# A change to a kernel

A Trainium2 kernel in raw Bass. Each change is traced through the code before it is run; then its result is given, and at the end why.

## The inputs

From the reference program:

~~~python
kernel_name = 'mk_decoder_preln_d1_seqx_r8_77fd4f'
~~~

The reference program's inputs, by name, type and shape:

~~~text
x: float32 [8, 128, 128]
ctx_1024: float32 [8, 128, 128]
mask_Bx1xSxS2_bk1: bool [8, 1, 128, 128]
L0_attn_Wq_w: float32 [128, 128]
L0_attn_Wq_b: float32 [128]
L0_attn_Wk_w: float32 [128, 128]
L0_attn_Wk_b: float32 [128]
L0_attn_Wv_w: float32 [128, 128]
L0_attn_Wv_b: float32 [128]
L0_attn_convq_w: float32 [128, 128, 3]
L0_attn_convq_b: float32 [128]
L0_attn_convk_w: float32 [128, 128, 3]
L0_attn_convk_b: float32 [128]
L0_attn_qproj_w: float32 [128, 256]
L0_attn_qproj_b: float32 [128]
L0_attn_kproj_w: float32 [128, 256]
L0_attn_kproj_b: float32 [128]
L0_attn_tau1_w: float32 [256, 1, 3]
L0_attn_tau1_b: float32 [256]
L0_attn_tau2_w: float32 [16, 256, 1]
L0_attn_tau2_b: float32 [16]
L0_attn_del1_w: float32 [256, 1, 3]
L0_attn_del1_b: float32 [256]
L0_attn_del2_w: float32 [16, 256, 1]
L0_attn_del2_b: float32 [16]
L0_attn_out_w: float32 [128, 128]
L0_attn_out_b: float32 [128]
L0_xattn_Wq: float32 [128, 128]
L0_xattn_bq: float32 [128]
L0_xattn_Wk: float32 [128, 128]
L0_xattn_bk: float32 [128]
L0_xattn_Wv: float32 [128, 128]
L0_xattn_bv: float32 [128]
L0_xattn_Wo: float32 [128, 128]
L0_xattn_bo: float32 [128]
L0_ffn_router_w: float32 [64, 128]
L0_ffn_e_bias: float32 [64]
L0_ffn_Wg: float32 [64, 128, 64]
L0_ffn_Wu: float32 [64, 128, 64]
L0_ffn_Wd: float32 [64, 64, 128]
L0_ffn_SWg: float32 [128, 128]
L0_ffn_SWu: float32 [128, 128]
L0_ffn_SWd: float32 [128, 128]
~~~

## The kernel

This version passes the check below. Parts that the changes do not touch are left out, as marked.

~~~python
from contextlib import ExitStack
import concourse.bass as bass
from concourse import mybir
F32 = mybir.dt.float32
F32R = mybir.dt.float32r
F16 = mybir.dt.float16
BF16 = mybir.dt.bfloat16
I32 = mybir.dt.int32
U8 = mybir.dt.uint8
ALU = mybir.AluOpType
ACT = mybir.ActivationFunctionType
AX = mybir.AxisListType
P = 128
B = 8
T = B * P
H, DK = 16, 8
G = 4
J = H // G
HALF = T // 2
E, I = 64, 64
PAIRS = E * I // P
GE = 8
TOP_GROUPS, TOP_K = 4, 8
ROUTE_SCALE = 2.5
# ... lines 25 to 36 stand in the diff
PACK_A = dict(ident=P, woT=P, ones_rows=1, wqT=P, wkT=P, wvT=P, cq=3 * P, ck=3 * P, qp1T=P, qp2T=P, kp1T=P, kp2T=P,
              tau1=6, tau1b=2, del1=6, del1b=2, tau2T=32, del2T=32,
              bq=1, bk=1, cqb=1, ckb=1, qpb=1, kpb=1, tau2b=1, bv=P, bo=P, del2b=H)
PACK_B = dict(wq=P, wk=P, wv=P, wo=P, bq=1, bk=1, bv=P, bo=P, routerT=E, e_bias=E)
# ... lines 41 to 46 left out
def decoder_layer(nc, x, ctxT, mask, pack_a, pack_b, w3, outT):
    cols_a, n_a = columns(PACK_A)
    cols_b, n_b = columns(PACK_B)
    with ExitStack() as ctx:
        def sb(name, shape, dt=F32):
            return ctx.enter_context(nc.sbuf_tensor(name, shape, dt))
        def sem(name):
            return ctx.enter_context(nc.semaphore(name))
        bank = [ctx.enter_context(nc.psum_tensor(f"bank{i}", [P, 512], F32)) for i in range(8)]
        kept = cols_a["ones_rows"][1]
        pa = sb("pa", [P, max(n_a, kept + E * I // 2)])
# ... lines 58 to 61 left out
        ring = sb("ring", [P, RING, 3, P])
        xres = sb("xres", [P, B, P])
        xnT = sb("xnT", [P, B, P + 2])
        qin = sb("qin", [P, B, P + 2])
        kin = sb("kin", [P, B, P + 2])
        two = sb("two", [P, 2, B, P])
        ctxs = two[:, 0, :, :]
        xn = two[:, 1, :, :]
        masku = sb("masku", [P, B, P], U8)
        maskb = sb("maskb", [P, B, P], BF16)
        identb = sb("identb", [P, P], BF16)
        identr = sb("identr", [P, P], F32R)
        warm = sb("warm", [P, 1])
# ... lines 75 to 81 stand in the diff
        probs = conv[:, :, :, :].rearrange("p a b t -> p (a b t)").rearrange("p (i j t) -> p i j t", i=8, j=J)
        tau2r = sb("tau2r", [P, 2, H, DK])
# ... lines 84 to 88 left out
        khl = [sb(f"khl{n}", [P, 2, B, P], F32R) for n in range(2)]
        pick = sb("pick", [P, 4, G, P], F32R)
        qst = sb("qst", [P, G, B, P], F32R)
        kst = [sb(f"kst{n}", [P, G, B, P], F32R) for n in range(2)]
        kbd = sb("kbd", [P, 2, G, J, P], F32R)
        qbd = sb("qbd", [P, 2, G, J, P], F32R)
# ... lines 95 to 101 stand in the diff
        xhl = khl[1][:, :, :, :].rearrange("p a b t -> p a (b t)")
        flat_tau, flat_q = (t[:, :, :].rearrange("p b t -> p (b t)") for t in (tauT, qc))
        flat_k = kin[:, :, :].rearrange("p b t -> p (b t)")
        HB, HE = B // 2, B // 2 * E
        sc = flat_tau[:, 0:2 * HE].rearrange("p (b e) -> p b e", b=B)
        masked, replaced = (flat_tau[:, HE * i:HE * i + HE].rearrange("p (b e) -> p b e", b=HB) for i in (2, 3))
        gcmp = flat_q[:, 0:3 * HE].rearrange("p (i b g f) -> p i b g f", i=3, b=HB, g=GE)
        coef = flat_q[:, 3 * HE:4 * HE].rearrange("p (b e) -> p b e", b=HB)
# ... lines 110 to 123 stand in the diff
        outs = qc[:, :, :].rearrange("p (c b) t -> p c (b t)", c=2)
        hhi = qbd[:, 0, :, :, :].rearrange("p g j t -> p g (j t)")
        hlo = qbd[:, 1, :, :, :].rearrange("p g j t -> p g (j t)")
        ld_x, ld_a, ld_b, ld_ctx, ld_mask = (sem(f"ld_{n}") for n in ("x", "a", "b", "ctx", "mask"))
        ld_w = [sem(f"ld_w{i}") for i in range(RING)]
        dve_step = sem("dve_step")
# ... lines 130 to 132 left out
        xn_ready = sem("xn_ready")
# ... lines 134 to 175 left out
        scores_ready = sem("scores_ready")
        coef_ready = sem("coef_ready")
        coefT_done = sem("coefT_done")
        coefT_ready = sem("coefT_ready")
        xhi_ready = sem("xhi_ready")
        xlo_ready = sem("xlo_ready")
        x3T_ready = sem("x3T_ready")
        whigu_ready = sem("whigu_ready")
        wlogu_ready = sem("wlogu_ready")
        whid_ready = sem("whid_ready")
        wlod_ready = sem("wlod_ready")
        rows_ready = sem("rows_ready")
        ones_ready = sem("ones_ready")
        sel_ready = sem("sel_ready")
        bank4_zeroed = sem("bank4_zeroed")
        values_scaled = sem("values_scaled")
        coefb_done = sem("coefb_done")
        gate_done = sem("gate_done")
        up_done = sem("up_done")
        silu_done = sem("silu_done")
        gu_done = sem("gu_done")
        h_done = sem("h_done")
        hhi_ready = sem("hhi_ready")
        hlo_ready = sem("hlo_ready")
        down_done = sem("down_done")
# ... lines 201 to 205 left out
            def link(ins):
                ins.then_inc(step, 1)
                count[0] += 1
                eng.wait_ge(step, count[0])
            return link, count
        def normalise(eng, link, n, lo, hi, fused):
            v, y, a, vh = (nwt[:, i, lo:hi] for i in range(4))
            eng.wait_ge(stats_ready, B * n + hi)
            link(eng.tensor_scalar(v, mv[:, lo:hi, 1], EPS, None, ALU.add))
            link(eng.tensor_scalar(vh, v, -0.5, None, ALU.mult))
            link(eng.tensor_scalar(y.bitcast(I32), v.bitcast(I32), -0.5, RSQRT_MAGIC, ALU.mult, ALU.add))
            for _ in range(3):
                link(eng.tensor_tensor(a, vh, y, ALU.mult))
                link(eng.tensor_tensor(a, a, y, ALU.mult))
                if fused:
                    link(eng.scalar_tensor_tensor(out=y, in0=a, scalar=1.5, in1=y, op0=ALU.add, op1=ALU.mult))
                else:
                    link(eng.tensor_scalar(a, a, 1.5, None, ALU.add))
                    link(eng.tensor_tensor(y, y, a, ALU.mult))
            if n > 0:
                eng.wait_ge(xT_done, 2 * n - 1 + lo // 4)
            for b in range(lo, hi):
                eng.tensor_scalar(xn[:, b, :], xres[:, b, :], mv[:, b, 0:1], nwt[:, 1, b:b + 1],
                                  ALU.subtract, ALU.mult).then_inc(xn_ready, 1)
        def add_bias(eng, bias, lo, hi, done):
            eng.wait_ge(xn_ready, done)
            eng.tensor_tensor(xres[:, lo:hi, :], xres[:, lo:hi, :],
                              bias.unsqueeze(1).broadcast_to([P, hi - lo, P]), ALU.add).then_inc(bias_added, 1)
        def wait(eng, signal, value):
            if not isinstance(value, int) or value > 0:
                eng.wait_ge(signal, value)
# ... lines 237 to 252 stand in the diff
            sp.dma_start(pa[:, 0:n_a], pack_a).then_inc(ld_a, 16)
            sp.dma_start(ctxs[:, :, :], ctxT.rearrange("p (b t) -> p b t", b=B)).then_inc(ld_ctx, 16)
            sp.dma_start(pb[:, :], pack_b).then_inc(ld_b, 16)
            sp.dma_start(masku[:, :, :], mask.rearrange("b q k -> q b k")).then_inc(ld_mask, 16)
            w3v = w3.rearrange("p (n m c) -> p n m c", m=3, c=P)
            for pair in range(RING):
                sp.dma_start(ring[:, pair, :, :], w3v[:, pair, :, :]).then_inc(ld_w[pair], 16)
            sp.wait_ge(rows_ready, 3)
            for s in range(1, STEPS):
                n, b = s // B, s % B
                sp.wait_ge(kst_ready, G * (2 * n + b // 4 + 1))
                wait(sp, scored, G * (s - 1))
# ... lines 265 to 280 stand in the diff
            sp.wait_ge(stored, 32)
        @block.tensor
        def _(pe):
# ... lines 284 to 287 left out
            def turn_inputs(n, c, out):
                for b in range(4 * c, 4 * c + 4):
                    pe.wait_ge(xn_ready, B * n + b + 1)
                    last = pe.transpose(out[:, P * (b % 4):P * (b % 4) + P], xn[:, b, :], ident)
                last.then_inc(xT_done, 1)
# ... lines 293 to 313 left out
            for c in range(2):
                for k in range(3):
                    last = mm(bank[5 + c][:, :], foldq[:, k, :], half(qin, c, k), k == 0, k == 2)
# ... lines 317 to 319 left out
            for c in range(2):
                for r in range(2):
                    last = mm(bank[3 + c][:, :], tau2r[:, r, :, :], conv[:, r, 4 * c:4 * c + 4, :], r == 0, r == 1)
                last.then_inc(tau_done, 1)
            pe.wait_ge(in_copied, 4)
            for c in range(2):
                for k in range(3):
                    last = mm(bank[7 - 7 * c][:, :], foldk[:, k, :], half(kin, c, k), k == 0, k == 2)
# ... lines 328 to 330 left out
            def values(n, c, out):
                for b in range(4 * c, 4 * c + 4):
                    last = mm(out[:, P * (b % 4):P * (b % 4) + P], xnT[:, b, 1:1 + P] if n == 0 else ctxs[:, b, :],
# ... lines 334 to 348 left out
            for b in range(B):
                for r in range(2):
                    last = mm(bank[3][:, H * b:H * b + H], conv[:, 2 + r, b, :], pa[:, d0 + H * r:d0 + H * r + H],
# ... lines 352 to 426 left out
            def turn_on(s):
                pe.wait_ge(normed, s + 1)
                pe.transpose(bank[6][:, 0:P], on[:, :, :].rearrange("p h d -> p (h d)"), ident)\
                    .then_inc(on_turned, 1)
            def project(s):
                pe.wait_ge(on_copied, s + 1)
                mm(bank[6][:, P:2 * P], onT[:, :], A("woT") if s < B else Bw("wo")).then_inc(projected, 1)
# ... lines 434 to 448 left out
            def router_scores(c, out):
                pe.wait_ge(x3T_ready, c + 1)
                for b in range(4 * c, 4 * c + 4):
                    last = mm(out[:, E * (b % 4):E * (b % 4) + E], xnT[:, b, 1:1 + P], pb[:, r0:r1])
                last.then_inc(logits_done, 1)
# ... lines 454 to 463 left out
            for s in range(STEPS + 1):
# ... lines 465 to 531 left out
                    second_inputs(inputs)
                if s == STEPS - 2:
# ... lines 534 to 608 stand in the diff
            def half(t, c, shift=0):
                return t[:, 4 * c:4 * c + 4, shift:shift + P]
            def four(b):
                return bank[b][:, :].rearrange("p (b t) -> p b t", b=4)
            def copy_inputs(n, c, b):
                act.wait_ge(xT_done, 2 * n + c + 1)
                act.activation(half(xnT, c, 1), four(b), ACT.Copy).then_inc(xT_copied, 1)
# ... lines 616 to 619 left out
            def first_taps(n, w, bias):
                for r in range(2):
                    w0, b0 = cols_a[w][0] + 3 * r, cols_a[bias][0] + r
                    act.activation(conv[:, 2 * n + r, :, :], xnT[:, :, 0:P], ACT.Identity,
                                   bias=pa[:, b0:b0 + 1], scale=pa[:, w0:w0 + 1]).then_inc(conv_part, 1)
            def gelu(n):
                for r in range(2):
                    act.wait_ge(conv_done, 2 * n + r + 1)
                    act.activation(conv[:, 2 * n + r, :, :], conv[:, 2 * n + r, :, :], ACT.Gelu).then_inc(gelu_done, 1)
            def biased(dst, n, bias, banks):
                for c in range(2):
                    act.wait_ge(in_done, 2 * n + c + 1)
                    act.activation(half(dst, c, 1), four(banks[c]), ACT.Identity, bias=A(bias)).then_inc(in_copied, 1)
# ... lines 633 to 666 left out
            for j in range(2):
                r = slice(32 * j, 32 * j + 32)
                last = act.activation(kbd[r, 0, :, j, :], kst[0][r, :, 0, :].bitcast(F32), ACT.Copy)
# ... lines 670 to 680 left out
            def copy_on(s):
                act.wait_ge(on_turned, s + 1)
                wait(act, projected, s)
                act.activation(onT[:, :], bank[6][:, 0:P], ACT.Copy).then_inc(on_copied, 1)
            def exponential(s, g):
                i = G * s + g
                act.wait_ge(scoredT, i + 1)
                wait(act, pv_done, i - 7)
                act.activation(probs[:, i % 8, :, :].rearrange("p j t -> p (j t)"), bank[2 + i % 2][:, :],
                               ACT.Exp, scale=SCALE).then_inc(exped, 1)
            def queries_with_max(s):
                act.wait_ge(max_turned, s + 1)
                wait(act, scoredT, G * (s - 1))
                for j in range(2):
                    r = slice(32 * j, 32 * j + 32)
                    last = act.activation(qbd[r, s % 2, :, j, :], bank[5][r, :].rearrange("p (g t) -> p g t", g=G),
                                          ACT.Copy)
                last.then_inc(qbd_high, 1)
            def expert_inputs(c, b):
                act.wait_ge(xT_done, 4 + c + 1)
                act.activation(half(xnT, c, 1), four(b), ACT.Copy).then_inc(x3T_ready, 1)
                act.activation(xhl[:, 0, HALF * c:HALF * c + HALF].rearrange("p (b t) -> p b t", b=4),
# ... lines 703 to 713 stand in the diff
            def later_stacked(what, n, c, g):
                if what == "q":
                    act.wait_ge(q_stacked, G * c + g + 1)
                    act.activation(half(qst[:, g, :, :], c), four(7), ACT.Copy).then_inc(qst_ready, 1)
                elif what == "k":
                    stacked_keys(n, c, g)
            for s in range(STEPS + 1):
                inputs, making = {6: 0, 10: 1}.get(s), {7: 0, 11: 1}.get(s)
                more = [lambda e=e: later_stacked(*e) for e in AT_STEP.get(s, [])]
                if s < STEPS:
# ... lines 724 to 726 left out
                if making is not None:
                    act.wait_ge(q_done, 3 + making)
                    act.activation(half(qhl[:, 0, :, :], making), four(7), ACT.Identity, bias=Bw("bq"))\
# ... lines 730 to 741 left out
                if s < STEPS:
# ... lines 743 to 745 left out
                if s < STEPS:
# ... lines 747 to 751 left out
                if s == STEPS - 2:
                    expert_inputs(0, 7)
# ... lines 754 to 792 stand in the diff
            link, steps = chain(dve, dve_step)
            def stats_of(b):
# ... lines 795 to 798 left out
            def four(b):
                return bank[b][:, :].rearrange("p (b t) -> p b t", b=4)
            dve.wait_ge(ld_x, 16)
            for b in range(B):
                dve.bn_stats(stats[:, b, :], xres[:, b, :]).then_inc(dve_step, 1)
            steps[0] += B
            dve.wait_ge(dve_step, steps[0])
            for b in range(B):
                dve.bn_aggr(mv[:, b, :], stats[:, b, :]).then_inc(stats_ready, 1)
            normalise(dve, link, 0, 0, B, True)
            dve.wait_ge(ld_a, 16)
            t0 = cols_a["tau2T"][0]
            dve.tensor_copy(tau2r[:, :, :, :].rearrange("p r h d -> p (r h) d"),
                            pa[:, t0:t0 + 2 * H].unsqueeze(2).broadcast_to([P, 2 * H, DK])).then_inc(const_ready, 1)
# ... lines 813 to 830 left out
            for m, at in ((0, S_HI), (0, S_LO), (1, S_MID), (2, S_HI), (2, S_MID), (3, S_LO)):
                rows = pick[:, m, :, :].rearrange("p g r -> p (g r)").rearrange("p (h r) -> p h r", h=H)
                dve.wait_ge(rows_ready, 3)
                last = dve.tensor_copy(rows[:, :, at:at + DK], ident.rearrange("p (h d) -> p h d", h=H))
# ... lines 835 to 839 left out
            def values(n, c, bias, b0):
                dve.wait_ge(v_done, 2 * n + c + 1)
                for b in range(4 * c, 4 * c + 4):
                    last = dve.tensor_tensor(
# ... lines 844 to 872 left out
            for j in range(2, J):
                r = slice(32 * j, 32 * j + 32)
                last = dve.tensor_copy(kbd[r, 0, :, j, :], kst[0][r, :, 0, :].bitcast(F32))
# ... lines 876 to 882 left out
            def split_max(s):
                dve.wait_ge(maxed, G * s + G)
                wait(dve, max_turned, s)
                cols = negmax[:, :, :].rearrange("p g (j c) -> p g j c", j=J)
                link(dve.tensor_copy(cols[:, :, :, 0:1].bitcast(F32R), rawmax[:, s % 2, :, :].unsqueeze(3)))
                dve.tensor_tensor(cols[:, :, :, 1:2], rawmax[:, s % 2, :, :].unsqueeze(3), cols[:, :, :, 0:1],
                                  ALU.subtract).then_inc(max_split, 1)
            def queries_with_max(s):
                dve.wait_ge(max_turned, s + 1)
                wait(dve, scoredT, G * (s - 1))
                for j in range(2, J):
                    r = slice(32 * j, 32 * j + 32)
                    last = dve.tensor_copy(qbd[r, s % 2, :, j, :], bank[5][r, :].rearrange("p (g t) -> p g t", g=G))
                last.then_inc(qbd_ready, 1)
            def norm(s):
                dve.wait_ge(o_turned, s + 1)
                o = bank[6][:, :].rearrange("p (h c) -> p h c", h=H)
                link(dve.reciprocal(rec[:, :].unsqueeze(2), o[:, :, DK:DK + 1]))
                wait(dve, on_turned, s)
                dve.tensor_tensor(on[:, :, :], o[:, :, 0:DK], rec[:, :].unsqueeze(2).broadcast_to([P, H, DK]),
                                  ALU.mult).then_inc(normed, 1)
            def add_residual(s):
                b = s % B
                dve.wait_ge(projected, s + 1)
                dve.wait_ge(bias_added, 1 if s < B else 2 + b // 4)
# ... lines 908 to 930 stand in the diff
                taken[0] += n
                return flat_k[:, taken[0] - n:taken[0]]
            pairs = lambda w: scratch(NG * w).rearrange("p (n e) -> p n e", e=w)
# ... lines 934 to 978 stand in the diff
                dve.wait_ge(dve_step, steps[0])
                for b in range(HB):
# ... lines 981 to 996 stand in the diff
                dve.wait_ge(q_stacked, G * (2 + c) + g + 1)
                dve.tensor_copy(half(qst[:, g, :, :], c), four(5)).then_inc(qst_odd, 1)
# ... lines 999 to 1001 left out
            dve.tensor_tensor(edelta[:, :, :], bank[3][:, 0:B * H].rearrange("p (b h) -> p b h", b=B),
                              A("del2b").unsqueeze(1).broadcast_to([P, B, H]), ALU.add).then_inc(delta_sum, 1)
# ... lines 1004 to 1011 left out
            for s in range(STEPS + 1):
                ahead = s + 1 < STEPS
# ... lines 1014 to 1024 left out
                if ahead and not early:
                    c = 0 if s == 7 else 1
                    dve.wait_ge(qhi_ready, 3 + c)
                    dve.scalar_tensor_tensor(out=half(qhl[:, 1, :, :], c), in0=four(7), scalar=Bw("bq"),
                                             in1=half(qhl[:, 0, :, :], c).bitcast(F32), op0=ALU.add,
                                             op1=ALU.subtract).then_inc(qlo_ready, 1)
# ... lines 1031 to 1035 left out
                elif ahead:
                    second_stacked(c, 1)
                    maximum(s + 1, 0)
# ... lines 1039 to 1045 stand in the diff
                    maximum(s + 1, 2)
# ... lines 1047 to 1079 stand in the diff
                pool.memset(t[:, :, 0:1], 0.0).then_inc(pads_ready, 1)
                pool.memset(t[:, :, P + 1:P + 2], 0.0).then_inc(pads_ready, 1)
            pool.memset(kbd[:, :, :, :, :].bitcast(F32), 0.0).then_inc(rows_ready, 1)
            pool.memset(pick[:, :, :, :].bitcast(F32), 0.0).then_inc(rows_ready, 1)
            for v in vs:
# ... lines 1085 to 1089 left out
            for g in range(1, GE):
# ... lines 1091 to 1094 left out
            pool.tensor_scalar(maskb[:, :, :], masku[:, :, :], MASKED, None, ALU.mult).then_inc(mask_ready, 1)
            link, steps = chain(pool, pool_step)
            pool.wait_ge(delta_ready, 2)
            pool.wait_ge(v_copied, 2)
            v0 = vs[0][:, :, :, :].rearrange("p b h d -> p (b h) d")
            pool.tensor_tensor(v0, v0, edelta[:, :, :].rearrange("p b h -> p (b h)").unsqueeze(2)
                               .broadcast_to([P, B * H, DK + 1]), ALU.mult).then_inc(values_scaled, 1)
# ... lines 1102 to 1104 left out
            link(pool.tensor_tensor(i2[:, :], ident[:, 0:E], ident[:, E:2 * E], ALU.add))
            pool.tensor_copy(sel[:, :, :], i2[:, :].unsqueeze(2).broadcast_to([P, E, I])).then_inc(sel_ready, 1)
            pool.wait_ge(ld_b, 16)
# ... lines 1108 to 1126 stand in the diff
    import concourse.bacc as bacc
    from concourse.bass_utils import run_bass_kernel_spmd
# ... lines 1129 to 1133 left out
    row = lambda v: np.broadcast_to(v.reshape(1, -1), (P, v.size))
    taps = lambda w: w.transpose(0, 2, 1).reshape(P, 3 * P)
    second = lambda w: w.reshape(H, P, 2).transpose(1, 2, 0).reshape(P, 2 * H)
    part_a = dict(
        ident=np.eye(P, dtype=np.float32),
        ones_rows=col(np.float32(np.arange(P) % 32 < 2)), wqT=att("Wq_w").T, wkT=att("Wk_w").T, wvT=att("Wv_w").T,
        cq=taps(att("convq_w")), ck=taps(att("convk_w")),
        qp1T=att("qproj_w")[:, :P].T, qp2T=att("qproj_w")[:, P:].T,
        kp1T=att("kproj_w")[:, :P].T, kp2T=att("kproj_w")[:, P:].T,
# ... lines 1143 to 1169 left out
~~~

## The check

Each version is built for the chip and then run in the instruction-level simulator with its race detector on. The run must end, and the outputs must be finite and agree with the reference within bounds. A version can fail by a data race, a semaphore race, a deadlock, NaN or inf, wrong values, a read of memory that it has not written, or a refusal by the build. The simulator fills memory that was never written with NaN and refuses most reads of bytes that still belong to an earlier tile.

## Change 1, to the kernel above

~~~diff
--- before.py
+++ after.py
@@ -25,12 +25,12 @@
 EPS = 1e-5
 STEPS = 2 * B
 S_HI, S_MID, S_LO = 2, 2 + DK, 2 + 2 * DK
-UNITS = 2 * (PAIRS + 1)
+PER_HALF = PAIRS + 1
+UNITS = 2 * PER_HALF
 LAG = 3
-RING = 4
-PEELED = 4
+RING = 8
 BODY = 8
-TRIPS = 7
+LOOPS = ((8, 3), (40, 3))
 SCALE = DK ** -0.5
 MASKED = -1e15 / SCALE
 RSQRT_MAGIC = 1597463007.0
@@ -75,7 +75,8 @@
         stats = sb("stats", [P, B, 6])
         mv = sb("mv", [P, B, 2])
         nwt = sb("nwt", [P, 4, B])
-        foldq = sb("foldq", [P, 3, P])
+        oT = sb("oT", [P, G, P])
+        foldq = oT[:, 0:3, :]
         foldk = sb("foldk", [P, 3, P])
         foldb = sb("foldb", [P, 2])
         conv = sb("conv", [P, 4, B, P])
@@ -95,7 +96,6 @@
         vs = [sb(f"vs{n}", [P, B, H, DK + 1]) for n in range(2)]
         rawmax = sb("rawmax", [P, 2, G, J])
         negmax = sb("negmax", [P, G, P])
-        oT = sb("oT", [P, G, P])
         on = sb("on", [P, H, DK])
         rec = sb("rec", [P, H])
         onT = sb("onT", [P, P])
@@ -110,14 +110,15 @@
         sfc = flat_k[:, 0:HE].rearrange("p (b g e) -> p b g e", b=HB, g=GE)
         low = sb("low", [P, GE, GE])
         top8 = sb("top8", [P, B, 8])
-        chl = sb("chl", [P, B, 2, E], F16)
+        halves = conv[:, :, :, :].rearrange("p a b t -> p (a b t)").bitcast(F16)
+        chl = halves[:, 2 * T:3 * T].rearrange("p (b a e) -> p b a e", b=B, a=2)
         identh = sb("identh", [P, P], F16)
-        cT = sb("cT", [P, T], F16)
+        cT = halves[:, 3 * T:4 * T]
         sel = pa[:, kept:kept + E * I // 2].bitcast(F16).rearrange("p (e i) -> p e i", e=E)
         i2 = sb("i2", [P, E])
-        parts = khl[0][:, :, :, :].rearrange("p a b t -> p (a b) t")
-        whigu, wlogu = (parts[:, 4 * i:4 * i + 4, :].rearrange("p (k m) c -> p k m c", k=2) for i in range(2))
-        whid, wlod = (parts[:, 8 + 2 * i:10 + 2 * i, :] for i in range(2))
+        parts = kst[0][:, :, :, :].rearrange("p g b t -> p (g b) t")
+        whigu, wlogu = (parts[:, 8 * i:8 * i + 8, :].rearrange("p (k m) c -> p k m c", k=4) for i in range(2))
+        whid, wlod = (parts[:, 16 + 4 * i:20 + 4 * i, :] for i in range(2))
         sg = qin[:, :, 0:P]
         gu = conv[:, 0, :, :]
         hx = two[:, :, :, :].rearrange("p i (c b) t -> p (i c) b t", c=2)
@@ -237,16 +238,20 @@
         LATER = [(what, 0, 1, g) for g in range(G) for what in "qk"] + [("k", 1, c, g) for c in range(2) for g in range(G)]
         LATER[8:8], LATER[11:11] = [("v", 1, 0, 0)], [("v", 1, 1, 0)]
         AT_STEP = {0: LATER[0:4], 1: LATER[4:8], 2: LATER[8:11], 3: LATER[11:14], 4: LATER[14:16], 5: LATER[16:18]}
-        def loaded(pair, k):
-            return 16 * (pair // RING) + 16 if isinstance(pair, int) else 4 * (pair - k) + 16 * (k // RING) + 16
-        def over_units(eng, body, last):
-            for n in range(PEELED):
-                body(0, n)
-            with eng.Fori(0, TRIPS) as it:
-                for k in range(PEELED, PEELED + BODY):
-                    body(it, k)
-            for n in range(PEELED + BODY * TRIPS, last):
-                body(0, n)
+        def loaded(it, k):
+            return 16 * it + (16 * (k // RING) + 16)
+        def over_units(eng, body, last, first=0):
+            n = first
+            for start, trips in LOOPS:
+                if n <= start:
+                    for k in range(n, start):
+                        body(0, k)
+                    with eng.Fori(0, trips) as it:
+                        for k in range(start, start + BODY):
+                            body(it, k)
+                    n = start + BODY * trips
+            for k in range(n, last):
+                body(0, k)
         @block.sync
         def _(sp):
             sp.dma_start(xres[:, :, :], x.rearrange("(b p) d -> p b d", p=P)).then_inc(ld_x, 16)
@@ -265,16 +270,14 @@
                 for j in range(J):
                     sp.dma_start(kbd[32 * j:32 * j + 32, s % 2, :, j, :].bitcast(F32),
                                  kst[n][32 * j:32 * j + 32, :, b, :].bitcast(F32)).then_inc(kbd_ready[s % 2], 16)
-            def load(pair, slot):
-                sp.wait_ge(wlogu_ready, pair + (1 - RING))
-                sp.wait_ge(wlod_ready, pair + (1 - RING))
-                src = w3v[:, pair, :, :] if isinstance(pair, int) else w3v[:, bass.ds(pair, 1), :, :]\
+            def load(it, k):
+                n, pair = BODY * it + k, BODY * it + k % PER_HALF
+                sp.wait_ge(wlogu_ready, n + (1 - RING))
+                sp.wait_ge(wlod_ready, n + (1 - RING))
+                src = w3v[:, pair, :, :] if isinstance(it, int) else w3v[:, bass.ds(pair, 1), :, :]\
                     .rearrange("p o m c -> p (o m) c")
-                sp.dma_start(ring[:, slot, :, :], src).then_inc(ld_w[slot], 16)
-            with sp.Fori(0, (PAIRS - RING) // RING) as it:
-                for k in range(RING):
-                    load(RING * it + (RING + k), k)
-            load(PAIRS, PAIRS % RING)
+                sp.dma_start(ring[:, k % RING, :, :], src).then_inc(ld_w[k % RING], 16)
+            over_units(sp, load, UNITS, RING)
             for c in range(2):
                 sp.wait_ge(out_copied, c + 1)
                 sp.dma_start(outT[:, HALF * c:HALF * c + HALF], outs[:, c, :]).then_inc(stored, 16)
@@ -534,75 +537,81 @@
                     turn_inputs(2, 0, bank[7])
                 if s == STEPS - 1:
                     router_scores(0, bank[7])
-                if s >= 1:
+                if 1 <= s < STEPS:
                     turn_on(s - 1)
             def accumulate_residual(b):
                 pe.wait_ge(residual, B + b + 1)
                 pe.matmul(bank[b // 4][:, P * (b % 4):P * (b % 4) + P], xres[:, b, :], ident,
                           start=(b % 4 == 0), stop=False, skip_group_check=True)
-            def products(pair, n, k):
-                c, w = k % 2, k // 2 % 2
+            def products(it, k):
+                n, c, w, p = BODY * it + k, k // PER_HALF, k % 4, k % 2
                 xh, xl = xhl[:, 0, HALF * c:HALF * c + HALF], xhl[:, 1, HALF * c:HALF * c + HALF]
-                if c == 0:
-                    pe.wait_ge(wlogu_ready, pair + 1)
+                pe.wait_ge(wlogu_ready, n + 1)
                 for m, (out, signal, used) in enumerate((
-                        (bank[2 + c], gate_done, silu_done), (bank[4 + c], up_done, gu_done))):
+                        (bank[2 + p], gate_done, silu_done), (bank[4 + p], up_done, gu_done))):
                     wait(pe, used, n + (-1))
                     mm(out[:, :], whigu[:, w, m, :], xh, True, False)
                     mm(out[:, :], whigu[:, w, m, :], xl, False, False)
                     mm(out[:, :], wlogu[:, w, m, :], xh, False, True).then_inc(signal, 1)
-            project(STEPS - 1)
+            def turn_coefficients(c):
+                pe.wait_ge(coef_ready, c + 1)
+                for b in range(4):
+                    last = pe.transpose(bank[1][:, :].bitcast(F16)[:, P * b:P * b + P],
+                                        chl[:, 4 * c + b, :, :].rearrange("p a e -> p (a e)"), identh[:, :])
+                last.then_inc(coefT_done, 1)
             pe.wait_ge(xhi_ready, 1)
             pe.wait_ge(xlo_ready, 1)
             pe.wait_ge(exped, G * STEPS)
             pe.wait_ge(o_copied, STEPS)
-            products(0, 0, 0)
+            products(0, 0)
+            turn_on(STEPS - 1)
+            products(0, 1)
+            project(STEPS - 1)
             pe.wait_ge(maxed, G * STEPS)
-            for b in range(B):
+            for b in range(4):
                 accumulate_residual(b)
-            turn_inputs(2, 1, bank[3])
-            router_scores(1, bank[7])
-            pe.wait_ge(xhi_ready, 2)
-            pe.wait_ge(xlo_ready, 2)
-            def turn_coefficients(c):
-                pe.wait_ge(coef_ready, c + 1)
-                for b in range(4 * c, 4 * c + 4):
-                    last = pe.transpose(bank[7][:, :].bitcast(F16)[:, P * b:P * b + P],
-                                        chl[:, b, :, :].rearrange("p a e -> p (a e)"), identh[:, :])
-                last.then_inc(coefT_done, 1)
             def unit(it, k):
-                n, pair = BODY * it + k, BODY // 2 * it + k // 2
+                n, p = BODY * it + k, k % 2
                 peeled = isinstance(it, int)
-                c, w = k % 2, k // 2 % 2
-                if not peeled or n < UNITS:
-                    if peeled and n == 2:
-                        pe.wait_ge(scores_ready, 2)
-                        turn_coefficients(0)
-                    if peeled and n == 3:
-                        turn_coefficients(1)
-                    if not peeled or n > 0:
-                        products(pair, n, k)
-                    if peeled and n == 2:
-                        pe.wait_ge(coefT_ready, 1)
-                        pe.wait_ge(sel_ready, 1)
-                    if peeled and n == 3:
-                        pe.wait_ge(coefT_ready, 2)
-                    if not peeled or n >= 2:
-                        wait(pe, h_done, n + (-3))
-                        e0 = BODY * it + (2 * (k // 2) - 2)
-                        pe.matmul(bank[6 + c][:, :], sel[:, bass.ds(e0, 2), :].rearrange("p e i -> p (e i)"),
-                                  cT[:, HALF * c:HALF * c + HALF], start=True, stop=True).then_inc(coefb_done, 1)
+                if peeled and n == 1:
+                    turn_coefficients(0)
+                if peeled and n == PER_HALF - 1:
+                    pe.wait_ge(scores_ready, 2)
+                    turn_coefficients(1)
+                if peeled and n == PER_HALF:
+                    pe.wait_ge(xlo_ready, 2)
+                if not peeled or 2 <= n < UNITS:
+                    products(it, k)
+                if peeled and n == 1:
+                    pe.wait_ge(coefT_ready, 1)
+                    pe.wait_ge(sel_ready, 1)
+                    pe.wait_ge(residual, STEPS)
+                    pe.wait_ge(scores_ready, 1)
+                if peeled and n == PER_HALF + 1:
+                    pe.wait_ge(coefT_ready, 2)
+                    for b in range(4, B):
+                        accumulate_residual(b)
+                if not peeled or (n < UNITS and n % PER_HALF):
+                    c = k // PER_HALF
+                    wait(pe, h_done, n + (-1))
+                    e0 = 2 * BODY * it + (2 * (k - PER_HALF * c) - 2)
+                    pe.matmul(bank[6 + p][:, :], sel[:, bass.ds(e0, 2), :].rearrange("p e i -> p (e i)"),
+                              cT[:, HALF * c:HALF * c + HALF], start=True, stop=True).then_inc(coefb_done, 1)
                 if not peeled or n >= LAG:
-                    d, kd = BODY * it + (k - LAG), k - LAG
-                    c, w = kd % 2, kd // 2 % 2
-                    if c == 0:
-                        pe.wait_ge(wlod_ready, BODY // 2 * it + (kd // 2 + 1))
+                    kd = k - LAG
+                    w = kd % 4
+                    pe.wait_ge(wlod_ready, BODY * it + (kd + 1))
                     pe.wait_ge(hlo_ready, BODY * it + (kd + 1))
-                    acc, stop = bank[c][:, :], peeled and d >= UNITS - 2
-                    pe.matmul(acc, whid[:, w, :], hhi[:, kd % 4, :], start=False, stop=False, skip_group_check=True)
-                    pe.matmul(acc, whid[:, w, :], hlo[:, kd % 4, :], start=False, stop=False, skip_group_check=True)
-                    pe.matmul(acc, wlod[:, w, :], hhi[:, kd % 4, :], start=False, stop=stop,
+                    acc, stop = bank[kd // PER_HALF][:, :], peeled and kd % PER_HALF == PER_HALF - 1
+                    pe.matmul(acc, whid[:, w, :], hhi[:, w, :], start=False, stop=False, skip_group_check=True)
+                    pe.matmul(acc, whid[:, w, :], hlo[:, w, :], start=False, stop=False, skip_group_check=True)
+                    pe.matmul(acc, wlod[:, w, :], hhi[:, w, :], start=False, stop=stop,
                               skip_group_check=True).then_inc(down_done, 1)
+                if peeled and n == 4:
+                    turn_inputs(2, 1, bank[1])
+                if peeled and n == 6:
+                    pe.wait_ge(xhi_ready, 2)
+                    router_scores(1, bank[1])
             over_units(pe, unit, UNITS + LAG)
         @block.scalar
         def _(act):
@@ -703,11 +712,14 @@
                                four(b), ACT.Copy).then_inc(xhi_ready, 1)
             def router_scores(c):
                 act.wait_ge(logits_done, c + 1)
-                act.activation(sc[:, 4 * c:4 * c + 4, :].rearrange("p b e -> p (b e)"), bank[7][:, 0:HE],
+                act.activation(sc[:, 4 * c:4 * c + 4, :].rearrange("p b e -> p (b e)"), bank[7 - 6 * c][:, 0:HE],
                                ACT.Sigmoid).then_inc(scores_ready, 1)
-            def high_gate_up(pair, k):
-                act.wait_ge(ld_w[k % RING], loaded(pair, k))
-                act.activation(whigu[:, k % 2, :, :], ring[:, k % RING, 0:2, :], ACT.Copy).then_inc(whigu_ready, 1)
+            def high_gate_up(it, k):
+                act.wait_ge(ld_w[k % RING], loaded(it, k))
+                act.activation(whigu[:, k % 4, :, :], ring[:, k % RING, 0:2, :], ACT.Copy).then_inc(whigu_ready, 1)
+            def high_down(it, k):
+                act.wait_ge(ld_w[k % RING], loaded(it, k))
+                act.activation(whid[:, k % 4, :], ring[:, k % RING, 2, :], ACT.Copy).then_inc(whid_ready, 1)
             def second_stacked(c, g):
                 act.wait_ge(q_stacked, G * (2 + c) + g + 1)
                 act.activation(half(qst[:, g, :, :], c), four(7), ACT.Copy).then_inc(qst_ready, 1)
@@ -754,39 +766,42 @@
                 if s == STEPS - 1:
                     router_scores(0)
                     high_gate_up(0, 0)
-                    high_gate_up(1, 1)
+                    high_gate_up(0, 1)
+                    high_gate_up(0, 2)
                 if s >= 1:
                     copy_on(s - 1)
-            expert_inputs(1, 3)
-            router_scores(1)
             def unit(it, k):
-                n, pair, c = BODY * it + k, BODY // 2 * it + k // 2, k % 2
+                n, p = BODY * it + k, k % 2
+                peeled = isinstance(it, int)
                 act.wait_ge(gate_done, n + 1)
                 wait(act, gu_done, n + (-1))
-                act.activation(sg[:, 4 * c:4 * c + 4, :], four(2 + c), ACT.Silu).then_inc(silu_done, 1)
-                if c == 0 and (not isinstance(it, int) or 0 < pair < PAIRS):
-                    wait(act, up_done, n)
-                    high_gate_up(pair + 1, k // 2 + 1)
-                if not isinstance(it, int) or n > 0:
+                act.activation(sg[:, 4 * p:4 * p + 4, :], four(2 + p), ACT.Silu).then_inc(silu_done, 1)
+                if not peeled or 1 <= n < UNITS - 2:
+                    wait(act, up_done, n + (-1))
+                    high_gate_up(it, k + 2)
+                wait(act, down_done, n + (-3))
+                high_down(it, k)
+                if not peeled or n > 0:
                     high_product(it, k - 1)
-                if isinstance(it, int) and n in (1, 2):
-                    act.wait_ge(coefT_done, n)
-                    tokens = slice(HALF * (n - 1), HALF * n)
-                    act.activation(cT[:, tokens], bank[7][:, :].bitcast(F16)[:, tokens], ACT.Copy)\
+                if peeled and n in (0, PER_HALF - 1):
+                    c = n // (PER_HALF - 1)
+                    act.wait_ge(coefT_done, c + 1)
+                    act.activation(cT[:, HALF * c:HALF * c + HALF], bank[1][:, :].bitcast(F16)[:, 0:HALF], ACT.Copy)\
                         .then_inc(coefT_ready, 1)
+                if peeled and n == 4:
+                    expert_inputs(1, 1)
+                if peeled and n == 6:
+                    router_scores(1)
+                if peeled and n == UNITS - 1:
+                    high_product(it, k)
             def high_product(it, k):
-                n, c = BODY * it + k, k % 2
-                if isinstance(it, int) and n < 2:
-                    act.wait_ge(gu_done, n + 1)
-                else:
-                    act.wait_ge(h_done, BODY * it + (k - 1))
+                act.wait_ge(h_done, BODY * it + (k + 1))
                 wait(act, down_done, BODY * it + (k - 3))
                 act.activation(hhi[:, k % 4, :].rearrange("p (b t) -> p b t", b=4), hx[:, k % 4, :, :],
                                ACT.Copy).then_inc(hhi_ready, 1)
             over_units(act, unit, UNITS)
-            high_product(0, UNITS - 1)
-            for c in range(2):
-                act.wait_ge(down_done, UNITS - 1 + c)
+            for c in range(2):
+                act.wait_ge(down_done, PER_HALF * (c + 1))
                 act.activation(outs[:, c, :], bank[c][:, :], ACT.Copy).then_inc(out_copied, 1)
         @block.vector
         def _(dve):
@@ -908,23 +923,10 @@
                 dve.tensor_tensor(xres[:, b, :], xres[:, b, :], bank[6][:, P:2 * P], ALU.add).then_inc(residual, 1)
                 dve.wait_ge(residual, s + 1)
                 stats_of(b)
-            def low_gate_up(pair, k):
-                dve.wait_ge(whigu_ready, pair + 1)
-                dve.tensor_tensor(wlogu[:, k % 2, :, :], ring[:, k % RING, 0:2, :], whigu[:, k % 2, :, :].bitcast(F32),
+            def low_gate_up(it, k):
+                dve.wait_ge(whigu_ready, BODY * it + (k + 1))
+                dve.tensor_tensor(wlogu[:, k % 4, :, :], ring[:, k % RING, 0:2, :], whigu[:, k % 4, :, :].bitcast(F32),
                                   ALU.subtract).then_inc(wlogu_ready, 1)
-            def down_weights(pair, k):
-                dve.wait_ge(ld_w[k % RING], loaded(pair, k))
-                dve.tensor_copy(whid[:, k % 2, :], ring[:, k % RING, 2, :]).then_inc(whid_ready, 1)
-                dve.wait_ge(whid_ready, pair + 1)
-                dve.tensor_tensor(wlod[:, k % 2, :], ring[:, k % RING, 2, :], whid[:, k % 2, :].bitcast(F32),
-                                  ALU.subtract).then_inc(wlod_ready, 1)
-            def product(n, k, out):
-                c = k % 2
-                dve.wait_ge(silu_done, n + 1)
-                dve.wait_ge(up_done, n + 1)
-                return dve.tensor_tensor(out, sg[:, 4 * c:4 * c + 4, :], four(4 + c), ALU.mult).then_inc(gu_done, 1)
-            def shared_unit(n):
-                product(n, n, hx[:, n, :, :])
             NG = HB * GE
             taken = [HE]
             def scratch(n):
@@ -934,45 +936,42 @@
             a4, b4 = pairs(4), pairs(4)
             rounds = [(w, [pairs(w) for _ in range(4)]) for w in (2, 1)]
             gs, rank, chosen, wsum = scratch(NG).rearrange("p (b g) -> p b g", g=GE), scratch(NG), scratch(NG), scratch(HB)
-            def tournament(c):
-                bs = slice(HB * c, HB * c + HB)
+            half_of = lambda c: slice(HB * c, HB * c + HB)
+            def score_with_bias(c):
                 dve.wait_ge(scores_ready, c + 1)
-                link(dve.tensor_tensor(sfc[:, :, :, :].rearrange("p b g e -> p b (g e)"), sc[:, bs, :],
+                link(dve.tensor_tensor(sfc[:, :, :, :].rearrange("p b g e -> p b (g e)"), sc[:, half_of(c), :],
                                        Bw("e_bias").unsqueeze(1).broadcast_to([P, HB, E]), ALU.add))
-                s8 = sfc[:, :, :, :].rearrange("p b g e -> p (b g) e")
-                dve.tensor_tensor(a4, s8[:, :, 0:4], s8[:, :, 4:8], ALU.max).then_inc(dve_step, 1)
-                steps[0] += 1
+            s8 = sfc[:, :, :, :].rearrange("p b g e -> p (b g) e")
+            def first_round(c):
+                link(dve.tensor_tensor(a4, s8[:, :, 0:4], s8[:, :, 4:8], ALU.max))
                 link(dve.tensor_tensor(b4, s8[:, :, 0:4], s8[:, :, 4:8], ALU.min))
+            def last_rounds(c):
                 hi, lo = a4, b4
                 for width, (nh, t1, t2, nl) in rounds:
-                    for out, half_of, op in ((nh, hi, ALU.max), (t1, hi, ALU.min), (t2, lo, ALU.max)):
-                        dve.tensor_tensor(out, half_of[:, :, 0:width], half_of[:, :, width:2 * width], op)\
-                            .then_inc(dve_step, 1)
-                        steps[0] += 1
-                    dve.wait_ge(dve_step, steps[0])
+                    link(dve.tensor_tensor(t1, hi[:, :, 0:width], hi[:, :, width:2 * width], ALU.min))
+                    link(dve.tensor_tensor(t2, lo[:, :, 0:width], lo[:, :, width:2 * width], ALU.max))
+                    link(dve.tensor_tensor(nh, hi[:, :, 0:width], hi[:, :, width:2 * width], ALU.max))
                     link(dve.tensor_tensor(nl, t1, t2, ALU.max))
                     hi, lo = nh, nl
                 link(dve.tensor_tensor(gs, hi[:, :, 0].rearrange("p (b g) -> p b g", g=GE),
                                        lo[:, :, 0].rearrange("p (b g) -> p b g", g=GE), ALU.add))
-            def choose_groups(c):
-                flat = lambda i: gcmp[:, i, :, :, :].rearrange("p b g f -> p (b g) f")
+            f2 = lambda i: gcmp[:, i, :, :, :].rearrange("p b g f -> p b (g f)")
+            def compare_groups(c):
                 other = gs.unsqueeze(2).broadcast_to([P, HB, GE, GE])
                 own = gs.unsqueeze(3).broadcast_to([P, HB, GE, GE])
-                dve.tensor_tensor(gcmp[:, 0, :, :, :], other, own, ALU.is_gt).then_inc(dve_step, 1)
-                steps[0] += 1
+                link(dve.tensor_tensor(gcmp[:, 0, :, :, :], other, own, ALU.is_gt))
                 link(dve.tensor_tensor(gcmp[:, 1, :, :, :], other, own, ALU.is_equal))
+            def rank_groups(c):
                 dve.wait_ge(ones_ready, 3 + GE)
                 lowb = low[:, :, :].rearrange("p g f -> p (g f)").unsqueeze(1).broadcast_to([P, HB, GE * GE])
-                f2 = lambda i: gcmp[:, i, :, :, :].rearrange("p b g f -> p b (g f)")
                 link(dve.tensor_tensor(f2(2), f2(1), lowb, ALU.mult))
                 link(dve.tensor_tensor(f2(0), f2(0), f2(2), ALU.add))
-                link(dve.tensor_reduce(rank, flat(0), AX.X, ALU.add))
+            def mask_groups(c):
+                link(dve.tensor_reduce(rank, gcmp[:, 0, :, :, :].rearrange("p b g f -> p (b g) f"), AX.X, ALU.add))
                 link(dve.tensor_scalar(chosen, rank, TOP_GROUPS - 0.5, None, ALU.is_lt))
-                s8 = sfc[:, :, :, :].rearrange("p b g e -> p (b g) e")
-                m3 = masked[:, :, :].rearrange("p b (g e) -> p (b g) e", g=GE)
-                link(dve.tensor_tensor(m3, s8, chosen.unsqueeze(2).broadcast_to([P, NG, E // GE]), ALU.mult))
-            def choose_experts(c):
-                bs = slice(HB * c, HB * c + HB)
+                link(dve.tensor_tensor(masked[:, :, :].rearrange("p b (g e) -> p (b g) e", g=GE), s8,
+                                       chosen.unsqueeze(2).broadcast_to([P, NG, E // GE]), ALU.mult))
+            def pick_eight(c):
                 for b in range(HB):
                     dve.max(top8[:, b, :], masked[:, b, :]).then_inc(dve_step, 1)
                 steps[0] += HB
@@ -981,16 +980,19 @@
                     dve.match_replace(replaced[:, b, :], top8[:, b, :], masked[:, b, :], -3e38).then_inc(dve_step, 1)
                 steps[0] += HB
                 dve.wait_ge(dve_step, steps[0])
+            def keep_scores(c):
                 link(dve.tensor_tensor(coef[:, :, :], replaced[:, :, :], masked[:, :, :], ALU.not_equal))
-                link(dve.tensor_tensor(coef[:, :, :], coef[:, :, :], sc[:, bs, :], ALU.mult))
+                link(dve.tensor_tensor(coef[:, :, :], coef[:, :, :], sc[:, half_of(c), :], ALU.mult))
+            def sum_scores(c):
                 link(dve.tensor_reduce(wsum, coef[:, :, :], AX.X, ALU.add))
                 link(dve.tensor_scalar(wsum, wsum, 1e-20, None, ALU.add))
                 link(dve.reciprocal(wsum, wsum))
                 link(dve.tensor_scalar(wsum, wsum, ROUTE_SCALE, None, ALU.mult))
+            def coefficients(c):
                 link(dve.tensor_tensor(coef[:, :, :], coef[:, :, :], wsum.unsqueeze(2).broadcast_to([P, HB, E]),
                                        ALU.mult))
-                link(dve.tensor_copy(chl[:, bs, 0, :], coef[:, :, :]))
-                dve.tensor_tensor(chl[:, bs, 1, :], coef[:, :, :], chl[:, bs, 0, :], ALU.subtract)\
+                link(dve.tensor_copy(chl[:, half_of(c), 0, :], coef[:, :, :]))
+                dve.tensor_tensor(chl[:, half_of(c), 1, :], coef[:, :, :], chl[:, half_of(c), 0, :], ALU.subtract)\
                     .then_inc(coef_ready, 1)
                 dve.wait_ge(coef_ready, c + 1)
             def second_stacked(c, g):
@@ -1039,7 +1041,9 @@
                     maximum(s + 1, 1)
                     second_stacked(c, 3)
                 if s == STEPS:
-                    tournament(0)
+                    score_with_bias(0)
+                    first_round(0)
+                    last_rounds(0)
                 if s >= 1:
                     norm(s - 1)
                 if ahead and not early:
@@ -1047,33 +1051,40 @@
                     maximum(s + 1, 3)
                 if s == STEPS - 1:
                     low_gate_up(0, 0)
-                    low_gate_up(1, 1)
-                    down_weights(0, 0)
-            choose_groups(0)
+                    low_gate_up(0, 1)
+                    low_gate_up(0, 2)
+            compare_groups(0)
+            rank_groups(0)
+            mask_groups(0)
             add_residual(STEPS - 1)
-            normalise(dve, link, 2, 4, B, True)
-            choose_experts(0)
-            tournament(1)
-            choose_groups(1)
-            shared_unit(0)
-            shared_unit(1)
-            choose_experts(1)
+            pick_eight(0)
+            keep_scores(0)
+            sum_scores(0)
+            coefficients(0)
             def unit(it, k):
-                n, pair, c = BODY * it + k, BODY // 2 * it + k // 2, k % 2
-                if isinstance(it, int) and n < 2:
-                    return
-                product(n, k, gu[:, 4 * c:4 * c + 4, :])
-                if c == 0 and (not isinstance(it, int) or pair < PAIRS):
-                    low_gate_up(pair + 1, k // 2 + 1)
-                if c == 1:
-                    wait(dve, down_done, n + (-3))
-                    down_weights(pair, k // 2)
+                n, p = BODY * it + k, k % 2
+                peeled = isinstance(it, int)
+                dve.wait_ge(silu_done, n + 1)
+                dve.wait_ge(up_done, n + 1)
+                dve.tensor_tensor(gu[:, 4 * p:4 * p + 4, :], sg[:, 4 * p:4 * p + 4, :], four(4 + p), ALU.mult)\
+                    .then_inc(gu_done, 1)
+                if not peeled or 1 <= n < UNITS - 2:
+                    low_gate_up(it, k + 2)
                 dve.wait_ge(gu_done, n + 1)
-                dve.wait_ge(coefb_done, n + (-1))
                 wait(dve, hlo_ready, n + (-3))
-                dve.tensor_tensor(hx[:, k % 4, :, :], gu[:, 4 * c:4 * c + 4, :], four(6 + c), ALU.mult)\
-                    .then_inc(h_done, 1)
-            over_units(dve, unit, UNITS)
+                if peeled and n % PER_HALF == 0:
+                    dve.tensor_copy(hx[:, k % 4, :, :], gu[:, 4 * p:4 * p + 4, :]).then_inc(h_done, 1)
+                else:
+                    dve.wait_ge(coefb_done, n + (0 if k < PER_HALF else -1))
+                    dve.tensor_tensor(hx[:, k % 4, :, :], gu[:, 4 * p:4 * p + 4, :], four(6 + p), ALU.mult)\
+                        .then_inc(h_done, 1)
+            SECOND_ROUTER = {8: score_with_bias, 10: first_round, 12: last_rounds, 14: compare_groups, 16: rank_groups,
+                             18: mask_groups, 20: pick_eight, 22: keep_scores, 24: sum_scores, 26: coefficients}
+            for k in range(PER_HALF - 1):
+                unit(0, k)
+                if k in SECOND_ROUTER:
+                    SECOND_ROUTER[k](1)
+            over_units(dve, unit, UNITS, PER_HALF - 1)
         @block.gpsimd
         def _(pool):
             for t in (xnT, qin, kin):
@@ -1108,19 +1119,27 @@
             for c in range(2):
                 normalise(pool, link, 1, 4 * c, 4 * c + 4, False)
                 add_bias(pool, Bw("bo"), 4 * c, 4 * c + 4, B + 4 * c + 4)
-            normalise(pool, link, 2, 0, 4, False)
-            for c in range(2):
+            def low_inputs(c):
                 pool.wait_ge(xhi_ready, c + 1)
                 pool.wait_ge(x3T_ready, c + 1)
                 pool.tensor_tensor(xhl[:, 1, HALF * c:HALF * c + HALF].rearrange("p (b t) -> p b t", b=4),
                                    xnT[:, 4 * c:4 * c + 4, 1:1 + P],
                                    xhl[:, 0, HALF * c:HALF * c + HALF].bitcast(F32).rearrange("p (b t) -> p b t", b=4),
                                    ALU.subtract).then_inc(xlo_ready, 1)
+            normalise(pool, link, 2, 0, 4, False)
+            low_inputs(0)
+            normalise(pool, link, 2, 4, B, False)
             def unit(it, k):
-                pool.wait_ge(hhi_ready, BODY * it + (k + 1))
+                n = BODY * it + k
+                pool.wait_ge(whid_ready, n + 1)
+                pool.tensor_tensor(wlod[:, k % 4, :], ring[:, k % RING, 2, :], whid[:, k % 4, :].bitcast(F32),
+                                   ALU.subtract).then_inc(wlod_ready, 1)
+                pool.wait_ge(hhi_ready, n + 1)
                 pool.tensor_tensor(hlo[:, k % 4, :].rearrange("p (b t) -> p b t", b=4), hx[:, k % 4, :, :],
                                    hhi[:, k % 4, :].bitcast(F32).rearrange("p (b t) -> p b t", b=4),
                                    ALU.subtract).then_inc(hlo_ready, 1)
+                if isinstance(it, int) and n == 5:
+                    low_inputs(1)
             over_units(pool, unit, UNITS)
 def kernel(**inputs):
     import numpy as np
~~~

### Trace

1. Hunks in order.
- Constants: PER_HALF=33, UNITS=66, RING=8, LOOPS=((8,3),(40,3)).
- `foldq` becomes a view of `oT[:, 0:3, :]`.
- `chl` and `cT` become fp16 views of `conv`. The weight splits move from `khl[0]` to `kst[0]`, four slots each.
- `loaded` and `over_units` are rewritten, with two loops and a `first`.
- SP `load` runs for units 8 to 65 and rereads each pair once per token half.
- PE: `products` per unit, banks 2+p, 4+p, 6+p. `turn_on(15)` and `project(15)` move between products. `turn_inputs(2, 1, bank[1])` moves to n == 4, the router to n == 6, coefficient turns to bank 1.
- ACT: `high_down` added, `high_gate_up(it, k + 2)`, `expert_inputs(1, 1)` at n == 4, router at 6.
- DVE: down weights removed, router stages split, the first 32 units in plain Python, h slot `hx[:, k % 4]` from unit 0.
- Pool: `normalise(2, 4, B)` taken over from DVE, `wlod`, `low_inputs(1)` at n == 5.

2. Do the loops cover each unit once? ACT and Pool do 0..7, 8..31 (it 0..2, k 8..15), 32..39, 40..63, then 64, 65. PE goes on to 68. DVE does 0..31, then with first=32 the test `n <= start` skips (8,3) and gives 32..39, 40..63, 64, 65. SP with first=8 starts directly in the first loop. Pair for k=40, it=1 is 8+7=15, and unit 48 minus 33 is 15. The coverage is exact.

3. Can the ring be overwritten early? Load n waits `wlogu_ready` and `wlod_ready` at n-7, so unit n-8, the same slot, is split. For k+2=17, it=0, `loaded` gives 16*2+16=48, the third fill of slot 1. The fills of one slot are serial, so one semaphore per slot holds.

4. Split slots. `high_gate_up` in unit n overwrites the slot of unit n-2 and waits `up_done` n-1, which means unit n-2's last gate/up product is done. `low_gate_up(n+2)` follows `up_done` n+1. `high_down(n)` waits `down_done` n-3, so unit n-4 is done; Pool's `wlod` follows `whid_ready`. All three are covered.

5. PE banks. Unit n writes bank 2+p after `silu_done` n-1 and 4+p after `gu_done` n-1. Bank 6+p waits `h_done` n-1, so units up to n-2 are read. For n=1, bank 7 waits `scores_ready` 1; bank 6 at n=2 comes after `residual` 16. The second token half begins at 33 after `xlo_ready` 2. No bank conflict appears in the printed lines.

6. Views. `chl` covers fp32 elements 1024..1535 of `conv`, which is probs slot 2, and `cT` covers 1536..2047, slot 3. The first `chl` write follows `add_residual(15)`, which waits `projected` 16. PE issues that after `normed` 16, so all values products have ended. `gu` uses 0..1023 only. `foldq` is read by the input products long before attention fills `oT`. The last readers of `kst[0]` are partly left out; printed ones belong to layer 0, eight steps earlier.

7. Space: ring grows by 6144 bytes; foldq, chl and cT free 1536+2048+2048. The net is +512 bytes. Several allocations are left out, so the total cannot be formed.

8. What do hx slots alias now? `hx = two[...].rearrange("p i (c b) t -> p (i c) b t", c=2)`: slots 0,1 are `two[:, 0]` (ctxs), slot 2 is `two[:, 1, 0:4]` and slot 3 is `two[:, 1, 4:8]`. And `xn = two[:, 1, :, :]`. So slot 3 is exactly xn blocks 4..7. Slot 2's xn blocks were turned by `turn_inputs(2, 0, bank[7])` before the units, and that leads to `xhi_ready` 1 and product 0. Slot 2 is free.

9. Who still needs slot 3? Pool's `normalise(pool, link, 2, 4, B, False)` writes xn[4..7]. PE reads them in `if peeled and n == 4: turn_inputs(2, 1, bank[1])`, at the end of PE unit 4. Before the change that turn preceded all later units.

10. When does DVE write slot 3? In unit(0, 3): `tensor_tensor(hx[:, k % 4, :, :], ...)`. Its waits: `silu_done` 4, `up_done` 4, `gu_done` 4, `hlo_ready` 3-3=0 (skipped), `coefb_done` 3+0=3. Its `low_gate_up(5)` waits `whigu_ready` 6, met by ACT unit 3 after `up_done` 2.

11. Does any of these imply the turn? The third `coefb_done` increment comes from PE unit 3. `up_done` 4 comes from products(3). PE then does down product 0, products(4), coefficient product 4 with `h_done` 3, down product 1 with `hlo_ready` 2, and only then the turn. `h_done` 3 covers units 0..2, not unit 3. Nothing holds DVE's slot 3 write until `xT_done` 6; neither DVE unit 3 nor anything it waits for contains that semaphore. ACT waits it only in its n == 4 unit, which is after silu 3. So the h write of unit 3 and the transposes of xn[4..7] are unordered.

12. Is it also unordered against Pool's xn write? Pool's first unit outputs, `wlod_ready` 1 and `hlo_ready` 1, follow the normalisation, but PE's coefficient product 3 precedes its waits for them, and unit 3's chain asks neither. That pair is unordered too. In time, DVE can start the slot 3 write just after the third coefficient product, while PE has down product 0, six products of unit 4 and more to issue. The turn would then likely read h values as layer input.

13. Deadlock check: PE unit 4 needs silu 3, h 3 and hlo 2, all produced earlier; ACT unit 4 needs the turn, whose `xn_ready` comes from Pool before its units. PE unit 6 waits `xhi_ready` 2, from ACT unit 4. DVE's second router starts after unit 8. PE unit 1 waits `coef_ready` 1, and DVE's `add_residual(15)` needs `project(15)`, issued before. No cycle is found, so execution reaches the conflict.

14. Weighing: index arithmetic, ring, banks and views close. The moved turn at n == 4 leaves xn[4..7] live while DVE unit 3 writes the same bytes as `hx[:, 3]`, with no semaphore path on any schedule. The detector should report this before final values are compared. The forecast is a data race in SBUF.

Verdict before the run: it fails with a data race (chance of passing: 5 in 100).

### Result

The version failed with a data race.

~~~text
RaceCondition: Single-core race (core 0)
WRITE(two) without proper synchronization with prior op READ(two) which is PE instruction #825, but this WRITE is only synchronized with PE instructions through #811.
Prior Instruction I-1710 :  PE Matmult wait:S[xn_ready]>=21 out=[dt.float32@bank1_set:[[512, 128], [1, 128]]] in=[dt.float32@pa_set:[[2305, 128], [1, 128]], dt.float32@two_set+1536:[[2048, 128], [1, 128]]] start_tensor_calc=True stop_tensor_calc=True is_transpose=True tile_size=(128, 128) tile_position=(0, 0) 
Current Instruction I-4116 : DVE TensorTensor wait:S[coefb_done]>=3 out=[dt.float32@two_set+1536:[[2048, 128], [1, 512]]] in=[dt.float32@conv_set+512:[[4096, 128], [1, 512]], dt.float32@bank7_set:[[512, 128], [1, 512]]] op=AluOpType.mult  update:S[h_done]++1
~~~

## Trying a fix

Steps 9 to 11 found this fault. I-1710, PE's transpose with `xn_ready` 21, reads `two` from element 1536, `xn[4]`; I-4116 is DVE unit 3 writing `hx` slot 3 after `coefb_done` 3. That write must wait for `xT_done` 6.

~~~diff
--- before.py
+++ after.py
@@ -1073,4 +1073,6 @@
                 dve.wait_ge(gu_done, n + 1)
                 wait(dve, hlo_ready, n + (-3))
+                if peeled and n == 3:
+                    dve.wait_ge(xT_done, 6)
                 if peeled and n % PER_HALF == 0:
                     dve.tensor_copy(hx[:, k % 4, :, :], gu[:, 4 * p:4 * p + 4, :]).then_inc(h_done, 1)
~~~

The sixth `xT_done` comes with the last transpose of `xn[4..7]`, which itself follows Pool's writes, so both pairs are ordered. The new risk is a cycle: PE unit 4 needs `silu_done` 3, `gu_done` 3, `h_done` 3 and `hlo_ready` 2 before the turn, all produced without unit 3's h. None closes. A second race in left-out lines, or the space total, remains the main doubt. Chance of passing: 84 in 100.

The patched version passed the check.

The pass confirms that DVE's wait for `xT_done` 6 orders the slot 3 write and closes no cycle; it was not run on a chip. It cures the fault, giving up the overlap of unit 3's h write, and of what needs it, with PE unit 4 before the turn. "must wait for `xT_done` 6" is too strong: separate bytes for `hx` or `xn` would also serve. So would moving the turn ahead of PE unit 3's coefficient product, whose `coefb_done` increment DVE waits for.

## Why change 1 failed

The deciding rule is in the code and the message: a write needs a semaphore path from another engine's earlier read of the same bytes. Before the change `turn_inputs(2, 1, bank[3])` preceded every coefficient product, so DVE's `coefb_done` wait covered it. The Trainium skill's architecture page, "The Big Picture", calls unsynced concurrent access to the same memory a real hazard, so a chip could transpose h values as layer input (not run).

The trace in hindsight. The forecast before the change was right. Steps 8 to 11 decided it, and they hold.

Step 12 adds Pool's `normalise(pool, link, 2, 4, B, False)` write of the same blocks, also unordered against the slot 3 write. The message does not name that pair. The patched version orders it too, because the turn waits for `xn_ready` up to 24 before the sixth `xT_done`.

Steps 5 to 7 leaned in part on omitted lines, for the bank users, the readers of `kst[0]` and `foldq`, and the space total. The patched version keeps those parts and passed, which settles them for the check.

To carry over. When a transpose or other last read of a buffer is moved later into a pipelined loop, list every view that shares its bytes, and check for each slot's first write that a semaphore it waits on, directly or through a chain of waits, is incremented only after that read.
